# A change to a kernel

A Trainium2 kernel in raw Bass. Each change is traced through the code before it is run; then its result is given, and at the end why.

## The inputs

From the reference program:

~~~python
kernel_name = 'mk_gnn_resnorm_d4_gnn_r32_7fbdf9'
~~~

The reference program's inputs, by name, type and shape:

~~~text
x: float32 [50000, 128]
src: int32 [25000]
dst: int32 [25000]
edge_attr_128: float32 [25000, 128]
edge_attr_2: float32 [25000, 2]
edge_weight: float32 [25000]
node_vec: float32 [50000]
L0_gnn_w_time: float32 [128]
L0_gnn_b_time: float32 [128]
L0_gnn_W_q: float32 [128, 128]
L0_gnn_b_q: float32 [128]
L0_gnn_W_k: float32 [128, 128]
L0_gnn_b_k: float32 [128]
L0_gnn_W_v: float32 [128, 128]
L0_gnn_b_v: float32 [128]
L0_gnn_W_e: float32 [256, 128]
L0_gnn_W_skip: float32 [128, 128]
L0_gnn_b_skip: float32 [128]
L1_gnn_W1: float32 [128, 128]
L1_gnn_b1: float32 [128]
L1_gnn_Wr1: float32 [128, 128]
L1_gnn_br1: float32 [128]
L1_gnn_W2: float32 [128, 128]
L1_gnn_b2: float32 [128]
L1_gnn_Wr2: float32 [128, 128]
L1_gnn_br2: float32 [128]
L1_gnn_W3: float32 [128, 128]
L1_gnn_b3: float32 [128]
L2_gnn_W1_0: float32 [128, 128]
L2_gnn_W2_0: float32 [128, 128]
L2_gnn_W3_0: float32 [128, 128]
L2_gnn_W1_1: float32 [128, 128]
L2_gnn_W2_1: float32 [128, 128]
L2_gnn_W3_1: float32 [128, 128]
L3_gnn_w_edge: float32 [2, 2]
L3_gnn_w_attn: float32 [1, 258]
L3_gnn_w_e2n: float32 [128, 2]
~~~

## The kernel

This version passes the check below. Parts that the changes do not touch are left out, as marked.

~~~python
from contextlib import ExitStack
import numpy as np
import concourse.bass as bass
from concourse import mybir
F32 = mybir.dt.float32
BF16 = mybir.dt.bfloat16
I32 = mybir.dt.int32
ALU = mybir.AluOpType
ACT = mybir.ActivationFunctionType
AX = mybir.AxisListType
N = 50000
E = 25000
D = 128
P = 128
TILES = 196
SLOTS = TILES * P
K = 4
# ... lines 18 to 31 left out
EPS = 1e-5
# ... lines 33 to 39 left out
        self.sem, self.base, self.step, self.kind = sem, base, step, kind
    def at(self, events):
        return events * self.step + self.base
# ... lines 43 to 46 left out
        self.sem = ctx.enter_context(nc.semaphore(name))
        self.count = 0
    def one(self):
        self.count += 1
        return self.sem
    def so_far(self):
        return self.count
def graph_kernel(nc, a, out):
    ctx = ExitStack()
    with ctx:
# ... lines 57 to 60 left out
        def sb(name, shape, dt=F32, c=ctx):
            return c.enter_context(nc.sbuf_tensor(fresh(name), shape, dt))
# ... lines 63 to 108 left out
        def chunk(k):
            return slice(k * P, (k + 1) * P)
        ident = sb("ident", [P, P])
# ... lines 112 to 133 left out
        steps_v = Steps(nc, ctx, "vector_steps")
# ... lines 135 to 145 left out
        def settled(dve):
            dve.wait_ge(steps_v.sem, steps_v.so_far())
        w_first = sb("w_first", [P, D])
        b3_mid = sb("b3_mid", [P, K, D])
# ... lines 150 to 174 left out
        to_load += [(b3_mid[:, k, :], a["L1_gnn_b3"].partition_broadcast(P)) for k in range(K)]
# ... lines 176 to 191 left out
        with nc.Block() as block:
            @block.gpsimd
            def _(pool):
                for m in (ident, ident_b):
# ... lines 196 to 199 left out
                for m in (ident, ident_b):
# ... lines 201 to 207 left out
        with ExitStack() as st:
# ... lines 209 to 324 left out
            with ps, nc.Block() as block:
# ... lines 326 to 336 left out
                def _(pe):
                    pe.matmul(tot_ps[:, 0:HI], ones[:, :], count[:, 0, :], start=True, stop=True)
                    pe.matmul(pre_ps[:, 0:HI], above[:, :], count[:, 0, :], start=True, stop=True).then_inc(turned.sem, 1)
                    for c, w in CH:
                        mm = pe.transpose(tr_ps[1][0:w, chunk(c)], count[:, 1, c * P:c * P + w], ident[:, :])
                    mm.then_inc(turned.sem, 1)
                    pe.wait_ge(turned_out.sem, turned_out.at(1))
                    for c, w in CH:
                        mm = pe.transpose(tr_ps[0][0:w, chunk(c)], tail[:, c * P:c * P + w], ident[:, :])
                    mm.then_inc(turned.sem, 1)
                @block.vector
                def _(dve):
# ... lines 349 to 378 left out
                    for s, at in ((1, 2), (0, 3)):
                        dve.wait_ge(turned.sem, turned.at(at))
                        for c, w in CH:
                            dve.tensor_copy(tab[0:w, c, :, s], tr_ps[s][0:w, chunk(c)]).then_inc(steps_v.one(), 1)
# ... lines 383 to 405 left out
            with ps, nc.Block() as block:
# ... lines 407 to 504 left out
                def _(pe):
                    pe.matmul(run_ps[:, 0:HI], ident[:, :], start[:, :], start=True, stop=True, skip_group_check=True).then_inc(turned.sem, 1)
                    for t in range(TILES + 2):
                        if t < TILES:
# ... lines 509 to 518 left out
                            pe.matmul(r_ps[t % 2][:, 0:P], colb[:, (t // K) % 2, t % K, :], ident[:, :], start=True, stop=True).then_inc(along.sem, 1)
# ... lines 520 to 542 left out
        def line_up(pe, to, values):
            pe.transpose(to[0:ROWS, 0:P], values[:, 0::2], ident[:, :])
            return pe.transpose(to[0:ROWS, P:LONG], values[:, 1::2], ident[:, :])
        def line_back(pe, to, lines):
            pe.transpose(to[:, 0:ROWS], lines[:, 0:P], ident[0:ROWS, 0:ROWS])
            return pe.transpose(to[:, P:P + ROWS], lines[:, P:LONG], ident[0:ROWS, 0:ROWS])
        def put_back(dve, to, made):
            dve.tensor_copy(to[:, 0::2], made[:, 0:ROWS]).then_inc(steps_v.one(), 1)
            dve.tensor_copy(to[:, 1::2], made[:, P:P + ROWS]).then_inc(steps_v.one(), 1)
        def carry_pe(pe, o_ps, source, ways, col, shift, first):
            pe.wait_ge(lined_out.sem, lined_out.at(first + 1))
            for v in range(ways):
                mm = pe.matmul(o_ps[0:1, v * P:v * P + ROWS], source[:, v, col:col + 1], ident[0:ROWS, 0:ROWS], start=True, stop=True)
# ... lines 556 to 608 left out
        with ExitStack() as st:
# ... lines 610 to 619 left out
            with ExitStack() as ps, nc.Block() as block:
# ... lines 621 to 633 left out
                def _(pe):
# ... lines 635 to 638 left out
                    pe.matmul(o_ps[0:1, 0:ROWS], node[:, 1:2], ident[0:ROWS, 0:ROWS], start=True, stop=True)
                    pe.matmul(o_ps[0:1, P:P + ROWS], node[:, LONG:LONG + 1], ident[0:ROWS, 0:ROWS], start=True, stop=True).then_inc(lined.sem, 1)
# ... lines 641 to 644 left out
                    pe.matmul(o_ps[0:1, 0:ROWS], least[:, 0:1], ident[0:ROWS, 0:ROWS], start=True, stop=True)
                    pe.matmul(o_ps[0:1, P:P + ROWS], least[:, 1:2], ident[0:ROWS, 0:ROWS], start=True, stop=True)
# ... lines 647 to 690 left out
        with ExitStack() as st:
# ... lines 692 to 716 left out
            with ExitStack() as ps, nc.Block() as block:
# ... lines 718 to 765 left out
                def _(pe):
                    pe.wait_ge(consts.sem, consts.at(1))
                    for it in range(GROUPS + 4):
                        n = it
                        if n < GROUPS:
                            for j in range(3):
# ... lines 772 to 777 left out
                                for k in range(K):
                                    rows = xd[:, n % SX, k, :] if j == 2 else xm[:, n % SE, k, j * D:(j + 1) * D]
                                    mm = pe.transpose(x_ps[j][:, chunk(k)], rows, ident[:, :])
# ... lines 781 to 794 left out
                        if 0 <= n < GROUPS:
# ... lines 796 to 799 left out
                            for k in range(K):
                                mm = pe.matmul(al_ps[n % 2][:, 2 * k:2 * k + 2], prod_t[:, n % 2, chunk(k)], halves[:, :], start=True, stop=True)
                            mm.then_inc(dotted.sem, 1)
                @block.scalar
                def _(act):
                    act.wait_ge(consts.sem, consts.at(1))
                    for it in range(GROUPS + 4):
                        n = it
                        if n < GROUPS:
# ... lines 809 to 811 left out
                            act.activation(turns[:, n % 2, :], arg[:, n % 2, :], ACT.Identity, bias=round_up[:, 0:1], scale=float(1 / (2 * np.pi))).then_inc(turns_ready.sem, 1)
# ... lines 813 to 833 left out
                        if 0 <= n < GROUPS:
# ... lines 835 to 837 left out
                            act.activation(q_t[:, n % 2, :], q_ps[:, :], ACT.Identity, bias=b_q[:, 0:1]).then_inc(q_ready.sem, 1)
                        n = it - 3
                        if 0 <= n < GROUPS:
# ... lines 841 to 843 left out
                            act.activation(v_t[:, n % 3, :], kv_ps[n % 2][:, :], ACT.Identity, bias=b_v[:, 0:1]).then_inc(v_ready.sem, 1)
                @block.vector
                def _(dve):
# ... lines 847 to 856 left out
                    def prepare():
                        dve.tensor_tensor(w_first[:, :], w_first[:, :], ident[:, :], ALU.add).then_inc(steps_v.one(), 1)
                        dve.tensor_scalar(centre[:, :], ident[:, :], -1.0 / D, None, ALU.add).then_inc(steps_v.one(), 1)
                        settled(dve)
                        for j, source in enumerate((w_first[:, :], b_first[:, :], b3_mid[:, 0, :], weights["L1_gnn_W3"][:, :], a0[:, 0, :])):
# ... lines 862 to 873 left out
                        dve.tensor_scalar(b3_mid[:, :, :], b3_mid[:, :, :], row_sum[:, 2:3], None, ALU.subtract).then_inc(steps_v.one(), 1)
                        settled(dve)
                        dve.tensor_copy(row_f[:, B_THIRD, :], b3_mid[0:3, 0, :]).then_inc(steps_v.one(), 1)
# ... lines 877 to 887 left out
                        dve.tensor_scalar(row_left[:, :, :], row_parts[:, 0, :, :], ident[0:3, 0:1], None, ALU.mult).then_inc(steps_v.one(), 1)
                        for j in (1, 2):
                            settled(dve)
                            dve.scalar_tensor_tensor(row_left[:, :, :], row_parts[:, j, :, :], ident[0:3, j:j + 1], row_left[:, :, :], ALU.mult, ALU.add).then_inc(steps_v.one(), 1)
# ... lines 892 to 942 left out
        with ExitStack() as st:
# ... lines 944 to 948 left out
            with ExitStack() as ps, nc.Block() as block:
# ... lines 950 to 960 left out
                def _(pe):
                    pe.transpose(w_ps[:, 0:D], weights["L2_gnn_W3_0"][:, :], ident[:, :]).then_inc(w_turned.sem, 1)
# ... lines 963 to 1009 left out
        with ExitStack() as st:
# ... lines 1011 to 1024 left out
            with ExitStack() as ps, nc.Block() as block:
# ... lines 1026 to 1047 left out
                def _(pe):
                    for n in range(GROUPS):
# ... lines 1050 to 1053 left out
                        for k in range(K):
                            pe.matmul(y_ps[n % 3][:, chunk(k)], xd_in[:, n % SG, chunk(k)], w_first[:, :], start=False, stop=False)
                        pe.wait_ge(scanned.sem, scanned.at(n + 1))
                        for k in range(K):
                            mm = pe.matmul(y_ps[n % 3][:, chunk(k)], agg_t[:, n % 3, chunk(k)], centre[:, :], start=False, stop=k == K - 1)
                        mm.then_inc(made_y.sem, 1)
                @block.scalar
                def _(act):
                    for it in range(GROUPS + 2):
# ... lines 1063 to 1067 left out
                        if n < GROUPS:
# ... lines 1069 to 1071 left out
                            act.activation(flat(sq[:, n % 2, :, :]), y_ps[n % 3][:, :], ACT.Square).then_inc(squared.sem, 1)
                @block.vector
                def _(dve):
                    for it in range(GROUPS + 3):
# ... lines 1076 to 1079 left out
                            dve.tensor_tensor(v_in[:, s, :], v_in[:, s, :], attn_b[:, s, :], ALU.mult).then_inc(weighted.sem, 1)
                            if n >= 3:
                                dve.wait_ge(made_y.sem, made_y.at(n - 2))
                            dve.wait_ge(weighted.sem, weighted.at(n + 1))
                            if n >= 1:
                                dve.wait_ge(scanned.sem, scanned.at(n))
                            dve.tensor_tensor_scan(agg_t[:, n % 3, :], cont_g[:, s, :], v_in[:, s, :],
                                                   agg_t[:, (n - 1) % 3, G - 1:G] if n else 0.0, ALU.mult, ALU.add).then_inc(scanned.sem, 1)
                        n = it - 1
                        if 0 <= n < GROUPS:
                            dve.wait_ge(squared.sem, squared.at(n + 1))
                            if n >= 2:
                                dve.wait_ge(rooted.sem, rooted.at(n - 1))
                            dve.tensor_reduce(ss[:, n % 2, :], sq[:, n % 2, :, :], AX.X, ALU.add).then_inc(steps_v.one(), 1)
                            settled(dve)
                            dve.tensor_scalar(ss[:, n % 2, :], ss[:, n % 2, :], 1.0 / D, EPS, ALU.mult, ALU.add).then_inc(spread_ready.sem, 1)
                        n = it - 2
                        if 0 <= n < GROUPS:
                            dve.wait_ge(rooted.sem, rooted.at(n + 1))
                            dve.reciprocal(inv[:, n % 2, :], inv[:, n % 2, :]).then_inc(steps_v.one(), 1)
                            if n >= 3:
                                dve.wait_ge(x1_out[n % 3].sem, x1_out[n % 3].at(n // 3))
                            settled(dve)
                            dve.tensor_tensor(x1[:, n % 3, :, :], y_ps[n % 3][:, :].rearrange("p (k d) -> p k d", k=K),
                                              inv[:, n % 2, :].unsqueeze(2).to_broadcast([P, K, D]), ALU.mult).then_inc(x1_ready.sem, 1)
            retire([(s, GROUPS) for s in (weighted, scanned, made_y, squared, x1_ready)])
            for s in (spread_ready, rooted):
# ... lines 1107 to 1113 stand in the diff
        steps_n = Steps(nc, ctx, "dense_steps")
        with ExitStack() as st:
            x = sb("x_n", [P, 6, K, D], F32, st)
            x_t = sb("x_t_n", [P, 2, G], F32, st)
            x1 = sb("x1_n", [P, 2, K, D], F32, st)
            y2 = sb("y2_n", [P, 6, K, D], F32, st)
            y2_t = sb("y2_t_n", [P, 4, G], F32, st)
            g1_s = sb("g1_s_n", [P, 2, G], F32, st)
            g1_t = sb("g1_t_n", [P, 3, G], F32, st)
            sq1 = sb("sq1_n", [P, K, D], F32, st)
            sq2 = sb("sq2_n", [P, K, D], F32, st)
            half_u = sb("half_u", [P, K, D], F32, st)
            u = sb("u_n", [P, 3, K, D], F32, st)
            lk = sb("lk_n", [P, 2, K, D], F32, st)
            x2s = sb("x2s_n", [P, 2, K, D], F32, st)
            g1o = sb("g1o_n", [P, 2, K, D], F32, st)
            dotw = sb("dotw_n", [P, K, D], F32, st)
            dotk = sb("dotk_n", [P, 2, K], F32, st)
            x4 = sb("x4_n", [P, 3, K, D], F32, st)
            ss1 = sb("ss1_n", [P, K], F32, st)
            ss2 = sb("ss2_n", [P, 5, K], F32, st)
            stats = sb("stats_n", [P, K, 6], F32, st)
            moments = sb("moments_n", [P, 2, K, 2], F32, st)
            spread = sb("spread_n", [P, 2, 3, K], F32, st)
            inv = sb("inv_n", [P, 2, 3, K], F32, st)
            inv_2 = sb("inv_2", [P, 4, K], F32, st)
# ... lines 1140 to 1157 left out
            def nodes_of(table, g):
                at = min((g - GROUPS + FILLED) * G, N - G)
# ... lines 1160 to 1186 left out
            def dense_pe(pe, it):
                g = it - 1
                if 0 <= g < NG:
# ... lines 1190 to 1193 left out
                    for k in range(K):
                        mm = pe.matmul(nm_ps[g % 2][:, chunk(k)], x_t[:, g % 2, chunk(k)], w_first[:, :], start=False, stop=k == K - 1)
                    mm.then_inc(made_1.sem, 1)
                g = it
                if g < NG:
# ... lines 1199 to 1201 left out
                    for k in range(K):
                        mm = pe.transpose(nx_ps[:, chunk(k)], x[:, g % 6, k, :], ident[:, :])
                    mm.then_inc(turned_x.sem, 1)
                g = it - 3
                if 0 <= g < NG:
# ... lines 1207 to 1211 left out
                    for k in range(K):
                        mm = pe.transpose(ny_ps[:, chunk(k)], y2[:, g % 6, k, :], ident[:, :])
# ... lines 1214 to 1221 left out
                if 0 <= g < NG:
# ... lines 1223 to 1225 left out
                    if edge(g):
                        for k in range(K):
                            mm = pe.matmul(nu_ps[g % 2][:, chunk(k)], g1_t[:, g % 3, chunk(k)], weights["L2_gnn_W3_1"][:, :], start=True, stop=True)
                    else:
                        for k in range(K):
                            pe.matmul(nu_ps[g % 2][:, chunk(k)], y2_t[:, g % 4, chunk(k)], w_under[:, :], start=k == 0, stop=False, skip_group_check=True)
                        for k in range(K):
                            mm = pe.matmul(nu_ps[g % 2][:, chunk(k)], g1_t[:, g % 3, chunk(k)], w_over[:, :], start=False, stop=k == K - 1, skip_group_check=True)
                    mm.then_inc(made_3.sem, 1)
                    if edge(g):
                        pe.wait_ge(yt_ready.sem, yt_ready.at(min(g + 4, NG)))
                        for k in range(K):
                            mm = pe.transpose(ny_ps[:, chunk(k)], g1_t[:, g % 3, chunk(k)], ident[:, :])
                        mm.then_inc(turned_g.sem, 1)
            def dense_act(act, it):
# ... lines 1241 to 1244 left out
                if 0 <= g < NG:
                    act.wait_ge(made_1.sem, made_1.at(g + 1))
                    for k in range(K):
                        made = act.activation(sq1[:, k, :], nm_ps[g % 2][:, chunk(k)], ACT.Square, accum_out=ss1[:, k:k + 1])
                    made.then_inc(squared_1.sem, 1)
# ... lines 1250 to 1256 left out
                if 0 <= g < NG:
# ... lines 1258 to 1264 left out
                    act.activation(sq2[:, :, :], y2[:, g % 6, :, :], ACT.Square).then_inc(squared_2.sem, 1)
# ... lines 1266 to 1279 left out
                if 0 <= g < NG:
# ... lines 1281 to 1284 left out
                    if edge(g):
# ... lines 1286 to 1288 left out
                        for k in range(K):
                            made = act.activation(g1o[:, g % 2, k, :], ny_ps[:, chunk(k)], ACT.Copy, scale=inv_2[:, g % 4, k:k + 1])
                        made.then_inc(g1o_ready.sem, 1)
                g = it - 9
                if GROUPS <= g < NG:
# ... lines 1294 to 1297 left out
                    for k in range(K):
                        made = act.activation(x4[:, m % 3, k, :], u[:, g % 3, k, :], ACT.Identity,
                                              bias=shift[:, g % 2, k:k + 1], scale=inv[:, (it - 1) % 2, 1, k:k + 1])
                    made.then_inc(normed.sem, 1)
            def dense_dve(dve, it):
# ... lines 1303 to 1306 left out
                if 0 <= g < NG:
                    dve.wait_ge(leaked.sem, leaked.at(g + 1))
                    dve.tensor_tensor(flat(half_u[:, :, :]), nu_ps[g % 2][:, :], flat(lk[:, g % 2, :, :]), ALU.max).then_inc(halved.sem, 1)
                    factor = EPS if edge(g) else EPS * EPS
                    dve.tensor_scalar(rest[:, :], ss2[:, g % 5, :], factor / D, factor * EPS, ALU.mult, ALU.add).then_inc(own.one(), 1)
# ... lines 1312 to 1316 left out
                    for k in range(K):
                        dve.bn_stats(stats[:, k, :], u[:, g % 3, k, :]).then_inc(own.one(), 1)
# ... lines 1319 to 1321 left out
                    for k in range(K):
                        dve.bn_aggr(moments[:, g % 2, k, :], stats[:, k, :]).then_inc(own.one(), 1)
# ... lines 1324 to 1335 left out
                elif GROUPS <= g < NG:
                    dve.wait_ge(squared_2.sem, squared_2.at(g - 5))
                    for k in range(K):
                        made = dve.scalar_tensor_tensor(y2[:, g % 6, k, :], nm_ps[g % 2][:, chunk(k)], inv[:, now, 0, k:k + 1], b3_mid[:, k, :], ALU.mult, ALU.add)
                    made.then_inc(y2_ready.sem, 1)
# ... lines 1341 to 1347 left out
                if 0 <= g < NG:
                    dve.scalar_tensor_tensor(spread[:, now, 1, :], moments[:, g % 2, :, 1], 1.0 if edge(g) else 1.0 + EPS, rest[:, :], ALU.mult, ALU.add).then_inc(own.one(), 1)
# ... lines 1350 to 1353 left out
                if 0 <= g < GROUPS:
# ... lines 1355 to 1357 left out
                    dve.tensor_tensor(y2[:, g % 6, :, :], x1[:, g % 2, :, :], b3_mid[:, :, :], ALU.add).then_inc(y2_ready.sem, 1)
# ... lines 1359 to 1383 left out
                if 0 <= g < NG:
                    dve.wait_ge(squared_1.sem, squared_1.at(g + 1))
                    dve.tensor_scalar(spread[:, now, 0, :], ss1[:, :], 1.0 / D, EPS, ALU.mult, ALU.add).then_inc(own.one(), 1)
                g = it - 3
                if 0 <= g < GROUPS:
                    dve.wait_ge(summed_2.sem, summed_2.at(g + 1))
                    dve.tensor_scalar(spread[:, now, 2, :], ss2[:, g % 5, :], 1.0 / D, EPS, ALU.mult, ALU.add).then_inc(own.one(), 1)
# ... lines 1391 to 1461 left out
                    act.activation(scale[:, :], scale[:, :], ACT.Sqrt).then_inc(weighed.sem, 1)
                @block.vector
                def _(dve):
                    dve.tensor_copy(row_i[:, :], look[:, :, 0]).then_inc(steps_v.one(), 1)
                    dve.tensor_tensor(scale[:, :], deg[:, :], look[:, :, 1], ALU.mult).then_inc(steps_v.one(), 1)
                    dve.tensor_scalar(no_row[:, :], look[:, :, 0], float(NONE), None, ALU.is_ge).then_inc(steps_v.one(), 1)
                    settled(dve)
                    dve.tensor_single_scalar(part_of[:, 0, :], row_i[:, :], 2, ALU.logical_shift_right).then_inc(steps_v.one(), 1)
                    dve.tensor_single_scalar(part_of[:, 1, :], row_i[:, :], 9, ALU.logical_shift_right).then_inc(steps_v.one(), 1)
                    dve.tensor_single_scalar(part_of[:, 2, :], row_i[:, :], K - 1, ALU.bitwise_and).then_inc(steps_v.one(), 1)
                    settled(dve)
                    dve.tensor_single_scalar(part_of[:, 0, :], part_of[:, 0, :], P - 1, ALU.bitwise_and).then_inc(steps_v.one(), 1)
                    settled(dve)
                    dve.tensor_copy(lane_of[:, :], part_of[:, 0, :]).then_inc(turned_out.sem, 1)
                    dve.tensor_copy(split_of[:, :, :], part_of[:, 1:3, :]).then_inc(steps_v.one(), 1)
                    dve.reciprocal(scale[:, :], scale[:, :]).then_inc(weighed.sem, 1)
                    dve.scalar_tensor_tensor(src_row[:, :], no_row[:, :], lane[:, 0:1], look[:, :, 0], ALU.mult, ALU.add).then_inc(steps_v.one(), 1)
                    settled(dve)
                    dve.scalar_tensor_tensor(src_tile[:, :], split_of[:, 0, :], float(K), split_of[:, 1, :], ALU.mult, ALU.add).then_inc(steps_v.one(), 1)
                    dve.wait_ge(turned.sem, turned.at(1))
                    dve.tensor_copy(lane_l[:, :], p_ps[0:ROWS, 0:LONG]).then_inc(turned_out.sem, 1)
                    dve.wait_ge(weighed.sem, weighed.at(2))
                    settled(dve)
            for s, n in ((once_out, 1), (turned, 1), (turned_out, 2)):
                s.spent(n)
            retire([(weighed, 2)])
# ... lines 1488 to 1494 stand in the diff
            gs_f = sb("gs_f", [P, G], F32, st_f)
# ... lines 1496 to 1506 stand in the diff
            fa_ps, fm_ps, fg_ps, fn_ps = (bank(st_f, name) for name in ("fa_ps", "fm_ps", "fg_ps", "fn_ps"))
            fx_in = [signal(f"fx_in{s}", 16) for s in range(3)]
            fx_out = [signal(f"fx_out{s}", 16) for s in range(2)]
            f_turned_x, f_xt, f_made_1, f_squared_1, f_spread_1, f_rooted_1 = (
                signal("f_" + name) for name in ("turned_x", "xt", "made_1", "squared_1", "spread_1", "rooted_1"))
            f_y2, f_squared_2, f_summed_2, f_turned_y, f_yt, f_made_2, f_sloped = (
                signal("f_" + name) for name in ("y2", "squared_2", "summed_2", "turned_y", "yt", "made_2", "sloped"))
# ... lines 1514 to 1526 stand in the diff
                j = node_of(T, 21)
                if j >= 0:
                    sp.wait_ge(f_rows.sem, f_rows.at(j + 1))
                    sp.dma_start(filled_rows(out, j), x4_f[:, j % 2, :, :]).then_inc(fx_out[j % 2].sem, 16)
            def fill_pe(pe, T):
                j = node_of(T, 2)
                if j >= 0:
                    pe.wait_ge(f_xt.sem, f_xt.at(j + 1))
                    if j >= 1:
                        pe.wait_ge(f_y2.sem, f_y2.at(j))
                    pe.matmul(fm_ps[:, :], ones_b[:, :], row_three[:, B_FIRST, :, :].rearrange("p k d -> p (k d)"), start=True, stop=False)
                    for k in range(K):
                        mm = pe.matmul(fm_ps[:, chunk(k)], xt_f[:, chunk(k)], w_first[:, :], start=False, stop=k == K - 1)
                    mm.then_inc(f_made_1.sem, 1)
                j = node_of(T, 9)
                if j >= 0:
                    pe.wait_ge(f_yt.sem, f_yt.at(j + 1))
                    if j >= 1:
                        pe.wait_ge(f_g1.sem, f_g1.at(j))
                    pe.matmul(fg_ps[:, :], weights["L2_gnn_W3_0"][:, :], yt_f[:, :], start=True, stop=True).then_inc(f_made_2.sem, 1)
                j = node_of(T, 12)
                if j >= 0:
                    pe.wait_ge(f_g1.sem, f_g1.at(j + 1))
                    if j >= 1:
                        pe.wait_ge(f_halved.sem, f_halved.at(j))
                    for k in range(K):
                        mm = pe.matmul(fn_ps[:, chunk(k)], gt_f[:, chunk(k)], weights["L2_gnn_W3_1"][:, :], start=True, stop=True)
                    mm.then_inc(f_made_3.sem, 1)
# ... lines 1555 to 1569 stand in the diff
            def fill_act_early(act, T):
                j = node_of(T, 8)
                if j >= 0:
                    act.wait_ge(f_turned_y.sem, f_turned_y.at(j + 1))
                    if j >= 1:
                        act.wait_ge(f_made_2.sem, f_made_2.at(j))
                    act.copy(yt_f[:, :], fa_ps[:, :]).then_inc(f_yt.sem, 1)
                j = node_of(T, 1)
                if j >= 0:
                    act.wait_ge(f_turned_x.sem, f_turned_x.at(j + 1))
                    if j >= 1:
                        act.wait_ge(f_made_1.sem, f_made_1.at(j))
                    act.copy(xt_f[:, :], fa_ps[:, :]).then_inc(f_xt.sem, 1)
            def fill_act(act, T):
                j = node_of(T, 3)
                if j >= 0:
                    act.wait_ge(f_made_1.sem, f_made_1.at(j + 1))
                    if j >= 1:
                        act.wait_ge(f_spread_1.sem, f_spread_1.at(j))
                    for k in range(K):
                        made = act.activation(sq1_f[:, k, :], fm_ps[:, chunk(k)], ACT.Square, accum_out=ss1_f[:, k:k + 1])
                    made.then_inc(f_squared_1.sem, 1)
                j = node_of(T, 6)
                if j >= 0:
# ... lines 1594 to 1600 stand in the diff
                    if j >= 1:
                        act.wait_ge(f_g1.sem, f_g1.at(j))
                    act.activation(gs_f[:, :], fg_ps[:, :], ACT.Copy, scale=SLOPE).then_inc(f_sloped.sem, 1)
                j = node_of(T, 13)
                if j >= 0:
                    act.wait_ge(f_made_3.sem, f_made_3.at(j + 1))
                    if j >= 1:
                        act.wait_ge(f_halved.sem, f_halved.at(j))
                    act.activation(flat(lk_f[:, :, :]), fn_ps[:, :], ACT.Copy, scale=SLOPE).then_inc(f_leaked.sem, 1)
                j = node_of(T, 17)
                if j >= 0:
                    act.wait_ge(f_spread_2.sem, f_spread_2.at(j + 1))
                    act.activation(sp2_f[:, :], sp2_f[:, :], ACT.Sqrt).then_inc(f_rooted_2.sem, 1)
                j = node_of(T, 20)
                if j >= 0:
                    act.wait_ge(f_shift.sem, f_shift.at(j + 1))
# ... lines 1617 to 1623 stand in the diff
                if j >= 0:
                    act.wait_ge(f_spread_1.sem, f_spread_1.at(j + 1))
                    act.activation(sp1_f[:, :], sp1_f[:, :], ACT.Sqrt).then_inc(f_rooted_1.sem, 1)
            def fill_dve(dve, T):
                j = node_of(T, 4)
                if j >= 0:
                    dve.wait_ge(f_squared_1.sem, f_squared_1.at(j + 1))
                    dve.tensor_scalar(sp1_f[:, :], ss1_f[:, :], 1.0 / D, EPS, ALU.mult, ALU.add).then_inc(f_spread_1.sem, 1)
                j = node_of(T, 5)
                if j >= 0:
# ... lines 1634 to 1651 stand in the diff
                    if j >= 1:
                        dve.wait_ge(f_made_3.sem, f_made_3.at(j))
                    dve.tensor_tensor(gt_f[:, :], fg_ps[:, :], gs_f[:, :], ALU.max).then_inc(f_g1.sem, 1)
                j = node_of(T, 14)
# ... lines 1656 to 1675 stand in the diff
                    if j >= 2:
                        dve.wait_ge(f_rows.sem, f_rows.at(j - 1))
                    dve.reciprocal(inv2_f[:, j % 2, :], sp2_f[:, :]).then_inc(steps_v.one(), 1)
                    settled(dve)
                    dve.scalar_tensor_tensor(shift_f[:, j % 2, :], mom_f[:, j % 2, :, 0], -1.0, inv2_f[:, j % 2, :], ALU.mult, ALU.mult).then_inc(f_shift.sem, 1)
            def all_filled(sp):
                for s in range(2):
                    sp.wait_ge(fx_out[s].sem, fx_out[s].at(len(range(s, FILLED, 2))))
            SC, SM, SL = 7, 6, 8
            c_in = [signal(f"c_in{s}", 16) for s in range(SC)]
            c_gathered = [signal(f"c_gathered{s}", 16, "pool_queue") for s in range(SC)]
            own_in = [signal(f"own_in{s}", 16) for s in range(SM)]
            flag_in = [signal(f"flag_in{s}", 16) for s in range(SL)]
            x2_in = [signal(f"x2_in{s}", 16) for s in range(SM)]
            c_out = [signal(f"c_out{s}", 16) for s in range(3)]
            m_out = [signal(f"m_out{s}", 16) for s in range(3)]
            prepared, term_ready, turned_c, scanned_c, turned_c_out = (signal(s) for s in ("prepared", "term_ready", "turned_c", "scanned_c", "turned_c_out"))
            made_z, made_m, z_read, m_ready, row_ready = (signal(s) for s in ("made_z", "made_m", "z_read", "m_ready", "row_ready"))
            turned_own, own_ready, sloped_z = signal("turned_own"), signal("own_ready"), signal("sloped_z")
            u_ready, squared_u, summed_u = signal("u_ready"), signal("squared_u"), signal("summed_u")
            turned_x3, x3_ready, dotted_x3, dots_out = signal("turned_x3"), signal("x3_ready"), signal("dotted_x3"), signal("dots_out")
            shifted = signal("shifted")
            def uses(s, ways):
                return len(range(s, GROUPS, ways))
            def conv_gather(pool, table, bound, xg, base, freed):
                for n in range(GROUPS):
                    s = n % SC
                    if base:
                        pool.wait_ge(c_in[s].sem, c_in[s].at(n // SC + 1))
                    elif n >= SC:
                        pool.wait_ge(freed.sem, freed.at(n - SC + 1))
                    for k in range(K):
                        t = n * K + k
                        pool.indirect_dma_start(
# ... lines 1710 to 1725 left out
            def conv_hidden(part, table, bound, base_d, m_in_d, w_side, w_main, b_row, br_all, m_to, r_to):
                tag = f"c{part + 1}"
                with ExitStack() as st:
# ... lines 1729 to 1736 left out
                    with ExitStack() as ps, nc.Block() as block:
                        t_ps, m_ps = bank(ps, f"t_ps_{tag}"), bank(ps, f"m_ps_{tag}")
                        z_ps = [bank(ps, f"z_ps{s}_{tag}") for s in range(2)]
                        BASE = part * STEPS_H
# ... lines 1741 to 1763 left out
                        def conv_pe(pe, it):
                            n = it - 4
                            if 0 <= n < GROUPS:
# ... lines 1767 to 1770 left out
                                for k in range(K):
                                    mm = pe.matmul(z_ps[n % 2][:, chunk(k)], agg_t[:, n % 2, chunk(k)], weights[w_main][:, :], start=False, stop=k == K - 1)
                                mm.then_inc(made_z.sem, 1)
                            n = it - 3
                            if 0 <= n < GROUPS:
# ... lines 1776 to 1778 left out
                                for k in range(K):
                                    mm = pe.matmul(m_ps[:, chunk(k)], term_t[:, n % 2, chunk(k)], weights[w_side][:, :], start=True, stop=True)
                                mm.then_inc(made_m.sem, 1)
                            n = it - 1
                            if 0 <= n < GROUPS:
# ... lines 1784 to 1786 left out
                                for k in range(K):
                                    mm = pe.transpose(t_ps[:, chunk(k)], term[:, n % 3, k, :], ident[:, :])
                                mm.then_inc(turned_c.sem, 1)
                            fill_pe(pe, BASE + it)
                        def conv_act(act, it):
# ... lines 1792 to 1807 left out
                            if n < GROUPS:
# ... lines 1809 to 1812 left out
                                for k in range(K):
                                    made = act.activation(term[:, n % 3, k, :], xg[:, s, k, :], ACT.Copy, scale=scale[:, n * K + k:n * K + k + 1])
                                made.then_inc(prepared.sem if m_in is not None else term_ready.sem, 1)
# ... lines 1816 to 1832 left out
                        def _(sp):
                            for it in range(-6, STEPS_H):
# ... lines 1835 to 1842 left out
                        def _(pe):
                            for it in range(STEPS_H):
                                conv_pe(pe, it)
                        @block.scalar
                        def _(act):
                            for it in range(STEPS_H):
                                conv_act(act, it)
                        @block.vector
                        def _(dve):
                            for it in range(STEPS_H):
# ... lines 1853 to 1864 left out
            with ExitStack() as st:
# ... lines 1866 to 1877 left out
                with ExitStack() as ps, nc.Block() as block:
                    t_ps = [bank(ps, f"t_ps{s}_c3") for s in range(2)]
                    z_ps = [bank(ps, f"z_ps{s}_c3") for s in range(2)]
                    BASE = 2 * STEPS_H
# ... lines 1882 to 1899 left out
                    def third_pe(pe, it):
                        n = it - 3
                        if 0 <= n < GROUPS:
# ... lines 1903 to 1906 left out
                            for k in range(K):
                                mm = pe.matmul(z_ps[n % 2][:, chunk(k)], agg_t[:, n % 2, chunk(k)], w3_mid[:, :], start=False, stop=k == K - 1)
                            mm.then_inc(made_z.sem, 1)
                        n = it - 1
                        if 0 <= n < GROUPS:
# ... lines 1912 to 1914 left out
                            for k in range(K):
                                mm = pe.transpose(t_ps[n % 2][:, chunk(k)], term[:, n % 3, k, :], ident[:, :])
                            mm.then_inc(turned_c.sem, 1)
                        fill_pe(pe, BASE + it)
                    def third_act(act, it):
                        fill_act_early(act, BASE + it)
                        n = it - 7
                        if 0 <= n < GROUPS:
# ... lines 1923 to 1925 left out
                            for k in range(K):
                                made = act.activation(x2[:, n % 3, k, :], u[:, n % 4, k, :], ACT.Copy, scale=inv[:, n % 2, k:k + 1])
                            made.then_inc(row_ready.sem, 1)
                        fill_act(act, BASE + it)
                        n = it
                        if n < GROUPS:
# ... lines 1932 to 1935 left out
                            for k in range(K):
                                made = act.activation(term[:, n % 3, k, :], xg[:, s, k, :], ACT.Copy, scale=scale[:, n * K + k:n * K + k + 1])
                            made.then_inc(prepared.sem, 1)
# ... lines 1939 to 1945 left out
                        if 0 <= n < GROUPS:
# ... lines 1947 to 1949 left out
                            act.activation(sq[:, n % 2, :, :], u[:, n % 4, :, :], ACT.Square).then_inc(squared_u.sem, 1)
                    def third_dve(dve, it):
# ... lines 1952 to 1959 left out
                        if 0 <= n < GROUPS:
# ... lines 1961 to 1965 left out
                            dve.tensor_scalar(ss[:, n % 2, :], ss[:, n % 2, :], 1.0 / D, EPS, ALU.mult, ALU.add).then_inc(spread_ready.sem, 1)
# ... lines 1967 to 1980 left out
                    def _(sp):
                        for it in range(-4, STEPS_T):
# ... lines 1983 to 1989 left out
                    def _(pe):
                        for it in range(STEPS_T):
                            third_pe(pe, it)
                    @block.scalar
                    def _(act):
                        for it in range(STEPS_T):
                            third_act(act, it)
                    @block.vector
                    def _(dve):
                        for it in range(STEPS_T):
# ... lines 2000 to 2006 left out
            def conv_edges(part, table, base_d, own_d, w_main, w_own, final):
                tag = f"c{part + 1}"
                with ExitStack() as st:
# ... lines 2010 to 2028 left out
                    with ExitStack() as ps, nc.Block() as block:
# ... lines 2030 to 2034 left out
                        if not final:
                            BASE = 2 * STEPS_H + STEPS_T
                        STEPS = STEPS_F if final else STEPS_E
# ... lines 2038 to 2065 left out
                        def conv_pe(pe, it):
                            n = it - 3
                            if 0 <= n < GROUPS:
# ... lines 2069 to 2071 left out
                                for k in range(K):
                                    pe.matmul(z_ps[n % 2][:, chunk(k)], own_t[:, n % 3, chunk(k)], weights[w_own][:, :], start=k == 0, stop=False, skip_group_check=True)
                                pe.wait_ge(scanned_c.sem, scanned_c.at(n + 1))
                                for k in range(K):
                                    mm = pe.matmul(z_ps[n % 2][:, chunk(k)], agg_t[:, n % 2, chunk(k)], weights[w_main][:, :], start=False, stop=k == K - 1, skip_group_check=True)
                                mm.then_inc(made_z.sem, 1)
                            n = it - 7
                            if final and 0 <= n < GROUPS:
# ... lines 2080 to 2082 left out
                                for k in range(K):
                                    mm = pe.transpose(x_ps[:, chunk(k)], to[:, n % 3, k, :], ident[:, :])
                                mm.then_inc(turned_x3.sem, 1)
                            n = it - 1
                            if 0 <= n < GROUPS:
# ... lines 2088 to 2090 left out
                                for k in range(K):
                                    mm = pe.transpose(t_ps[n % TB][:, chunk(k)], term[:, n % 3, k, :], ident[:, :])
                                mm.then_inc(turned_c.sem, 1)
                            n = it
                            if n < GROUPS:
# ... lines 2096 to 2098 left out
                                for k in range(K):
                                    mm = pe.transpose(o_ps[:, chunk(k)], own[:, n % SM, k, :], ident[:, :])
                                mm.then_inc(turned_own.sem, 1)
                            n = it - 9
                            if final and 0 <= n < GROUPS:
# ... lines 2104 to 2106 left out
                                for k in range(K):
                                    mm = pe.matmul(d_ps[:, 2 * k:2 * k + 2], x3_t[:, n % 2, chunk(k)], a_cols[:, :], start=True, stop=True)
# ... lines 2109 to 2111 left out
                        def conv_act(act, it):
# ... lines 2113 to 2139 left out
                            if final and 0 <= n < GROUPS:
# ... lines 2141 to 2144 left out
                                for k in range(K):
                                    made = act.activation(to[:, n % 3, k, :], u[:, n % 3, k, :], ACT.Identity,
                                                          bias=shift[:, n % 2, k:k + 1], scale=inv[:, n % 2, k:k + 1])
                                made.then_inc(row_ready.sem, 1)
# ... lines 2149 to 2151 left out
                            if n < GROUPS:
                                act.wait_ge(prepared.sem, prepared.at(n + 1))
                                for k in range(K):
                                    made = act.activation(term[:, n % 3, k, :], term[:, n % 3, k, :], ACT.Copy, scale=inv_deg[:, n * K + k:n * K + k + 1])
                                made.then_inc(term_ready.sem, 1)
                        def conv_dve(dve, it):
# ... lines 2158 to 2189 left out
                            if 0 <= n < GROUPS and final:
# ... lines 2191 to 2198 left out
                                for k in range(K):
                                    dve.bn_stats(stats[:, k, :], u[:, n % 3, k, :]).then_inc(steps_v.one(), 1)
                                settled(dve)
                                for k in range(K):
                                    dve.bn_aggr(moments[:, n % 2, k, :], stats[:, k, :]).then_inc(steps_v.one(), 1)
# ... lines 2204 to 2206 left out
                                dve.tensor_scalar(spread[:, n % 2, :], moments[:, n % 2, :, 1], EPS, None, ALU.add).then_inc(spread_ready.sem, 1)
# ... lines 2208 to 2242 left out
        with ExitStack() as st:
# ... lines 2244 to 2260 left out
            with ExitStack() as ps, nc.Block() as block:
# ... lines 2262 to 2280 left out
                def _(pe):
                    line_up(pe, l_ps[0][:, 0:LONG], attn_in[:, 2, :]).then_inc(lined.sem, 1)
                    carry_pe(pe, o_ps[0], seen, 1, 0, 1, 0)
                    for t in range(TILES):
# ... lines 2285 to 2288 left out
                        pe.matmul(p_ps[t % 4][:, 0:TILES], one_hot[:, (t // K) % 3, chunk(t % K)], attn_in[:, 1, :], start=True, stop=True).then_inc(picks.sem, 1)
# ... lines 2290 to 2360 left out
        with ExitStack() as st:
# ... lines 2362 to 2372 left out
            x4 = sb("x4_f", [P, SF, K, D], F32, st)
# ... lines 2374 to 2376 left out
            with ExitStack() as ps, nc.Block() as block:
# ... lines 2378 to 2400 left out
                def _(pe):
                    pe.wait_ge(once_in.sem, once_in.at(1))
                    pe.transpose(f_ps[0][0:2, 0:P], e2n_cols[:, :], ident[:, :]).then_inc(turned.sem, 1)
                    pe.wait_ge(results.sem, results.at(1))
                    for n in range(GROUPS):
# ... lines 2406 to 2408 left out
                        for k in range(K):
                            mm = pe.matmul(f_ps[n % 3][:, chunk(k)], mean_in[:, n % SF, chunk(k)], e2n[:, :], start=True, stop=True)
                        mm.then_inc(made_f.sem, 1)
                @block.scalar
                def _(act):
                    for it in range(GROUPS + 1):
# ... lines 2415 to 2419 left out
                        if n < GROUPS:
# ... lines 2421 to 2423 left out
                            act.activation(sq[:, n % 2, :, :], y[:, n % 3, :, :], ACT.Square).then_inc(squared_u.sem, 1)
                @block.vector
                def _(dve):
# ... lines 2427 to 2434 left out
                    for it in range(GROUPS + 2):
# ... lines 2436 to 2442 left out
                        if 0 <= n < GROUPS:
# ... lines 2444 to 2448 left out
                            dve.tensor_scalar(ss[:, n % 2, :], ss[:, n % 2, :], 1.0 / D, EPS, ALU.mult, ALU.add).then_inc(spread_ready.sem, 1)
# ... lines 2450 to 2460 left out
def kernel(**inputs):
# ... lines 2462 to 2467 left out
    for name, x in inputs.items():
        x = np.ascontiguousarray(np.asarray(x).T if name in _TURNED else x)
# ... lines 2470 to 2475 left out
~~~

## The check

Each version is built for the chip and then run in the instruction-level simulator with its race detector on. The run must end, and the outputs must be finite and agree with the reference within bounds. A version can fail by a data race, a semaphore race, a deadlock, NaN or inf, wrong values, a read of memory that it has not written, or a refusal by the build. The simulator fills memory that was never written with NaN and refuses most reads of bytes that still belong to an earlier tile.

## Change 1, to the kernel above

~~~diff
--- before.py
+++ after.py
@@ -1107,7 +1107,7 @@
                 s.spent(GROUPS)
             retire([(g_in[s], 5 * shares(s, SG)) for s in range(SG)] + [(x1_out[s], shares(s, 3)) for s in range(3)])
         STEPS_H, STEPS_T, STEPS_E, STEPS_F = GROUPS + 6, GROUPS + 8, GROUPS + 5, GROUPS + 11
-        FILLED = (2 * STEPS_H + STEPS_T + STEPS_E - 22) // 4 + 1
+        FILLED = (2 * STEPS_H + STEPS_T + STEPS_E - 22) // 3 + 1
         NN = -(-N // G) - FILLED
         NG = GROUPS + NN
         LAG = 10
@@ -1488,7 +1488,7 @@
         with ExitStack() as st_f:
             x_f = sb("x_f", [P, 3, K, D], F32, st_f)
             xt_f = sb("xt_f", [P, G], F32, st_f)
-            y2_f = sb("y2_f", [P, 3, K, D], F32, st_f)
+            y2_f = sb("y2_f", [P, 4, K, D], F32, st_f)
             yt_f = sb("yt_f", [P, G], F32, st_f)
             sq1_f = sb("sq1_f", [P, K, D], F32, st_f)
             sq2_f = sb("sq2_f", [P, K, D], F32, st_f)
@@ -1496,11 +1496,11 @@
             gt_f = sb("gt_f", [P, G], F32, st_f)
             lk_f = sb("lk_f", [P, K, D], F32, st_f)
             half_f = sb("half_f", [P, K, D], F32, st_f)
-            u_f = sb("u_f", [P, 2, K, D], F32, st_f)
+            u_f = sb("u_f", [P, 3, K, D], F32, st_f)
             x4_f = sb("x4_f", [P, 2, K, D], F32, st_f)
             ss1_f, sp1_f, inv1_f = (sb(name, [P, K], F32, st_f) for name in ("ss1_f", "sp1_f", "inv1_f"))
             ss2_f, sp2_f = (sb(name, [P, K], F32, st_f) for name in ("ss2_f", "sp2_f"))
-            rest_f = sb("rest_f", [P, 3, K], F32, st_f)
+            rest_f = sb("rest_f", [P, 4, K], F32, st_f)
             stats_f = sb("stats_f", [P, K, 6], F32, st_f)
             mom_f = sb("mom_f", [P, 2, K, 2], F32, st_f)
             inv2_f, shift_f = sb("inv2_f", [P, 2, K], F32, st_f), sb("shift_f", [P, 2, K], F32, st_f)
@@ -1514,13 +1514,12 @@
             f_g1, f_made_3, f_leaked, f_halved, f_u, f_spread_2, f_rooted_2, f_shift, f_rows = (
                 signal("f_" + name) for name in ("g1", "made_3", "leaked", "halved", "u", "spread_2", "rooted_2", "shift", "rows"))
             def node_of(T, phase):
-                j, late = divmod(T - phase, 4)
+                j, late = divmod(T - phase, 3)
                 return j if late == 0 and 0 <= j < FILLED else -1
             def filled_rows(table, j):
                 return table[j * G:(j + 1) * G, :].rearrange("(p k) d -> p k d", k=K)
             def fill_sp(sp, T):
-                j = 0 if T == 0 else max(node_of(T, -3), 0) if node_of(T, -3) > 0 else -1
-                if j >= 0:
+                for j in range(2) if T == 0 else range(node_of(T, -3), node_of(T, -3) + 1) if node_of(T, -3) > 0 else ():
                     if j >= 3:
                         sp.wait_ge(f_turned_x.sem, f_turned_x.at(j - 2))
                     sp.dma_start(x_f[:, j % 3, :, :], filled_rows(a["x"], j)).then_inc(fx_in[j % 3].sem, 16)
@@ -1555,15 +1554,15 @@
                 j = node_of(T, 7)
                 if j >= 0:
                     pe.wait_ge(f_y2.sem, f_y2.at(j + 1))
-                    pe.wait_ge(f_xt.sem, f_xt.at(min(j + 2, FILLED)))
+                    pe.wait_ge(f_xt.sem, f_xt.at(min(j + 3, FILLED)))
                     for k in range(K):
-                        mm = pe.transpose(fa_ps[:, chunk(k)], y2_f[:, j % 3, k, :], ident[:, :])
+                        mm = pe.transpose(fa_ps[:, chunk(k)], y2_f[:, j % 4, k, :], ident[:, :])
                     mm.then_inc(f_turned_y.sem, 1)
                 j = node_of(T, 0)
                 if j >= 0:
                     pe.wait_ge(fx_in[j % 3].sem, fx_in[j % 3].at(j // 3 + 1))
-                    if j >= 2:
-                        pe.wait_ge(f_yt.sem, f_yt.at(j - 1))
+                    if j >= 3:
+                        pe.wait_ge(f_yt.sem, f_yt.at(j - 2))
                     for k in range(K):
                         mm = pe.transpose(fa_ps[:, chunk(k)], x_f[:, j % 3, k, :], ident[:, :])
                     mm.then_inc(f_turned_x.sem, 1)
@@ -1594,7 +1593,7 @@
                     act.wait_ge(f_y2.sem, f_y2.at(j + 1))
                     if j >= 1:
                         act.wait_ge(f_summed_2.sem, f_summed_2.at(j))
-                    act.activation(sq2_f[:, :, :], y2_f[:, j % 3, :, :], ACT.Square).then_inc(f_squared_2.sem, 1)
+                    act.activation(sq2_f[:, :, :], y2_f[:, j % 4, :, :], ACT.Square).then_inc(f_squared_2.sem, 1)
                 j = node_of(T, 10)
                 if j >= 0:
                     act.wait_ge(f_made_2.sem, f_made_2.at(j + 1))
@@ -1617,7 +1616,7 @@
                     if j >= 2:
                         act.wait_ge(fx_out[j % 2].sem, fx_out[j % 2].at(j // 2))
                     for k in range(K):
-                        made = act.activation(x4_f[:, j % 2, k, :], u_f[:, j % 2, k, :], ACT.Identity,
+                        made = act.activation(x4_f[:, j % 2, k, :], u_f[:, j % 3, k, :], ACT.Identity,
                                               bias=shift_f[:, j % 2, k:k + 1], scale=inv2_f[:, j % 2, k:k + 1])
                     made.then_inc(f_rows.sem, 1)
                 j = node_of(T, 4)
@@ -1634,18 +1633,18 @@
                     dve.wait_ge(f_rooted_1.sem, f_rooted_1.at(j + 1))
                     dve.reciprocal(inv1_f[:, :], sp1_f[:, :]).then_inc(steps_v.one(), 1)
                     settled(dve)
-                    if j >= 3:
-                        dve.wait_ge(f_turned_y.sem, f_turned_y.at(j - 2))
-                        dve.wait_ge(f_squared_2.sem, f_squared_2.at(j - 2))
+                    if j >= 4:
+                        dve.wait_ge(f_turned_y.sem, f_turned_y.at(j - 3))
+                        dve.wait_ge(f_squared_2.sem, f_squared_2.at(j - 3))
                     for k in range(K):
-                        made = dve.scalar_tensor_tensor(y2_f[:, j % 3, k, :], fm_ps[:, chunk(k)], inv1_f[:, k:k + 1], b3_mid[:, k, :], ALU.mult, ALU.add)
+                        made = dve.scalar_tensor_tensor(y2_f[:, j % 4, k, :], fm_ps[:, chunk(k)], inv1_f[:, k:k + 1], b3_mid[:, k, :], ALU.mult, ALU.add)
                     made.then_inc(f_y2.sem, 1)
                 j = node_of(T, 7)
                 if j >= 0:
                     dve.wait_ge(f_squared_2.sem, f_squared_2.at(j + 1))
                     dve.tensor_reduce(ss2_f[:, :], sq2_f[:, :, :], AX.X, ALU.add).then_inc(f_summed_2.sem, 1)
                     dve.wait_ge(f_summed_2.sem, f_summed_2.at(j + 1))
-                    dve.tensor_scalar(rest_f[:, j % 3, :], ss2_f[:, :], EPS * EPS / D, EPS * EPS * EPS, ALU.mult, ALU.add).then_inc(steps_v.one(), 1)
+                    dve.tensor_scalar(rest_f[:, j % 4, :], ss2_f[:, :], EPS * EPS / D, EPS * EPS * EPS, ALU.mult, ALU.add).then_inc(steps_v.one(), 1)
                 j = node_of(T, 11)
                 if j >= 0:
                     dve.wait_ge(f_sloped.sem, f_sloped.at(j + 1))
@@ -1656,20 +1655,20 @@
                 if j >= 0:
                     dve.wait_ge(f_leaked.sem, f_leaked.at(j + 1))
                     dve.tensor_tensor(flat(half_f[:, :, :]), fn_ps[:, :], flat(lk_f[:, :, :]), ALU.max).then_inc(f_halved.sem, 1)
-                    if j >= 2:
-                        dve.wait_ge(f_rows.sem, f_rows.at(j - 1))
+                    if j >= 3:
+                        dve.wait_ge(f_rows.sem, f_rows.at(j - 2))
                     dve.wait_ge(f_halved.sem, f_halved.at(j + 1))
-                    dve.tensor_tensor(u_f[:, j % 2, :, :], y2_f[:, j % 3, :, :], half_f[:, :, :], ALU.add).then_inc(f_u.sem, 1)
+                    dve.tensor_tensor(u_f[:, j % 3, :, :], y2_f[:, j % 4, :, :], half_f[:, :, :], ALU.add).then_inc(f_u.sem, 1)
                     dve.wait_ge(f_u.sem, f_u.at(j + 1))
                     for k in range(K):
-                        dve.bn_stats(stats_f[:, k, :], u_f[:, j % 2, k, :]).then_inc(steps_v.one(), 1)
+                        dve.bn_stats(stats_f[:, k, :], u_f[:, j % 3, k, :]).then_inc(steps_v.one(), 1)
                 j = node_of(T, 16)
                 if j >= 0:
                     settled(dve)
                     for k in range(K):
                         dve.bn_aggr(mom_f[:, j % 2, k, :], stats_f[:, k, :]).then_inc(steps_v.one(), 1)
                     settled(dve)
-                    dve.scalar_tensor_tensor(sp2_f[:, :], mom_f[:, j % 2, :, 1], 1.0 + EPS, rest_f[:, j % 3, :], ALU.mult, ALU.add).then_inc(f_spread_2.sem, 1)
+                    dve.scalar_tensor_tensor(sp2_f[:, :], mom_f[:, j % 2, :, 1], 1.0 + EPS, rest_f[:, j % 4, :], ALU.mult, ALU.add).then_inc(f_spread_2.sem, 1)
                 j = node_of(T, 19)
                 if j >= 0:
                     dve.wait_ge(f_rooted_2.sem, f_rooted_2.at(j + 1))
~~~

### Trace

1. Hunks in diff order.
- `FILLED` divisor 4 to 3.
- `y2_f` 3 to 4 slots.
- `u_f` 2 to 3 slots; `rest_f` 3 to 4 slots.
- `node_of` period 4 to 3; `fill_sp` issues two loads at T=0.
- PE phase 7: `f_xt` count `j + 2` to `j + 3`, `y2_f[:, j % 4]`; phase 0: `f_yt` wait from j>=3 at `j - 2`. Bank `fa_ps`.
- ACT phase 6 reads `y2_f` modulo 4; phase 20 reads `u_f` modulo 3.
- DVE phase 5: `y2_f` modulo 4, waits at `j - 3`; phase 7: `rest_f` modulo 4.
- DVE phase 14: `f_rows` from j>=3 at `j - 2`, new moduli; phase 16: `rest_f[:, j % 4, :]`.
- Not altered: `xt_f`, `yt_f`, `sp1_f`, `ss2_f`, `sp2_f`, `stats_f`, `mom_f`, `inv2_f`, `shift_f`, the four banks.

2. Counts. GROUPS = 49 if a group is 512 edges (25000/512 rounded up). STEPS_H = 55, STEPS_T = 57, STEPS_E = 54; 110+57+54 = 221, less 22 is 199. FILLED goes from 49+1 = 50 to 66+1 = 67. The last node's phase 21 falls at T = 198+21 = 219, inside 0..220. NN = 98-67 = 31, and `nodes_of` starts at 67*512 for g = 49, so no row group is lost between the two parts.

3. Loads. T=0 gives j = 0 and 1; T=3 gives `node_of(3, -3)` = 2; T=6 gives 3, waiting `f_turned_x.at(1)`, which is slot 0's reader, node 0. At T=-3 the value is 0 and the range is empty. Slots hold.

4. Does `fa_ps` get overwritten before it is read out? On PE x(j) stands at T=3j and y(j) at 3j+7, so the order is x0, x1, x2 (T=6), y0 (T=7), x3 (T=9), y1 (T=10). y0 waits `f_xt.at(3)`, the copies of x0 to x2. x3 waits `f_yt.at(1)`, the copy of y0. x1 at T=3 has no wait of its own, but phase 2 of node 0 at T=2 already waited `f_xt.at(1)`. At the tail the `min` holds the count at 67. The bank is safe.

5. Can the tighter waits lock up? PE at T=3j+7 now needs ACT's phase 1 of node j+2, also T=3j+7. That copy needs `f_turned_x` from T=3j+6 and `f_made_1.at(j+2)` from PE phase 2 of node j+1 at 3j+5, both earlier. PE phase 2 of node j at 3j+2 needs `f_y2.at(j)` from DVE phase 5 of node j-1, also T=3j+2; that needs `f_rooted_1.at(j)` from ACT at 3j+1. Neither producer looks forward to the waiting PE instruction. The convolution's own waits around them are partly left out; no cycle is visible.

6. First half buffers. `fm_ps` is freed by `f_y2.at(j)`, whose chain passes through `f_squared_1`. `ss1_f` at 3j+3 waits `f_spread_1.at(j)`, made at 3j+1. `sp1_f` is written at 3j+4 while node j-1's reciprocal ran at 3j+2, followed by `settled`. `y2_f` slot j%4 is rewritten at 3j+5: PE and ACT readers of node j-4 are covered by `at(j - 3)`, and DVE's phase 14 of node j-4 ran at 3j+2 and was awaited through `f_u`.

7. Middle buffers. `fg_ps` at 3j+9 waits `f_g1.at(j)`, made at 3j+8. `gt_f` at 3j+11 waits `f_made_3.at(j)` from 3j+9. `fn_ps` and `lk_f` wait `f_halved.at(j)` from 3j+11. `u_f` slot j%3 is rewritten at 3j+14 after `f_rows.at(j - 2)`, node j-3's row from ACT at 3j+11. `rest_f` is written at 3j+7 and read at 3j+16; its slot is reused at 3j+19. These are consistent.

8. `stats_f`: filled at 3j+14, read at 3j+16, refilled at 3j+17; closed by the `settled` after `bn_aggr`.

9. `sp2_f` is one slot of [P, K]. Is its lifetime shorter than three steps? It is written in phase 16 by `dve.scalar_tensor_tensor(sp2_f[:, :], ... ).then_inc(f_spread_2.sem, 1)`, rooted in place in ACT phase 17, and read in phase 19 by `dve.reciprocal(inv2_f[:, j % 2, :], sp2_f[:, :])`. The life is 16 to 19, exactly three steps. At the old period 4, node j+1 wrote at 4j+20, after the read at 4j+19. Now node j+1's phase 16 is T=3j+19, the same T as node j's phase 19.

10. In `fill_dve` the block for 16 stands before the block for 19. At T=19 (first convolution, BASE 0): phase 16 is node 1 and writes node 1's unrooted spread into `sp2_f`; phase 19 is node 0, waits `f_rooted_2.at(1)`, satisfied since ACT's T=17 step, and reads `sp2_f`. Node 0's root is gone before anyone inverted it.

11. Does any line order these accesses? Between the phase 16 write and the reciprocal, DVE waits only `f_rooted_2.at(j + 1)` and, for j>=2, `f_rows.at(j - 1)`. Neither depends on node j+1's spread, whose increment goes to `f_spread_2`; `settled` watches only `steps_v` and comes after the reciprocal. This is a read on the same engine of bytes just written, with no wait. The Trainium skill's VectorE page says the drain does not make a same-engine read-after-write safe without a semaphore.

12. The other engine: ACT's phase 17 for node 1 waits only `f_spread_2.at(2)`, which DVE has raised at the write, then runs `act.activation(sp2_f[:, :], sp2_f[:, :], ACT.Sqrt)`. No wait makes it follow node 0's reciprocal, so ACT may write `sp2_f` while DVE reads it. The ACT order at T=20 is only loop position, not a wait on that read.

13. Consequence on values: `inv2_f` for node 0 would be built from node 1's spread, rooted or not, so output rows would be wrong as well. All of nodes 0 to 65 meet this.

14. `mom_f`, two slots: node j is read by the shift at 3j+19 and its slot rewritten at 3j+22, later in DVE's queue. Nothing worse than step 9 there.

15. Weighing. The `y2_f`, `u_f`, `rest_f` and `fa_ps` rework is consistent; `sp2_f` kept one slot for a life equal to the new period. Its unordered accesses are met at T=19 of the first convolution, long before outputs are compared, on every schedule. With the race detector on, a data race on `sp2_f` is expected to be reported first; wrong values would be the next failure behind it.

Verdict before the run: it fails with a data race (chance of passing: 3 in 100).

### Result

The version failed with a data race.

~~~text
RaceCondition: Single-core race (core 0)
READ(sp2_f) without proper synchronization with prior op WRITE(sp2_f) which is DVE instruction #5021, but this READ is only synchronized with DVE instructions through #5020.
Prior Instruction I-29835 : DVE TensorScalarPtr wait:S[vector_steps]>=1078 out=[dt.float32@sp2_f_set:[[4, 128], [1, 4]]] in=[dt.float32@mom_f_set+9:[[16, 128], [2, 4]], 1.00001, dt.float32@rest_f_set+4:[[16, 128], [1, 4]]] op0=AluOpType.mult reverse0=False op1=AluOpType.add reverse1=False apply_transpose=False is_tensor_scalar_addr=False is_scalar_tensor_tensor=True is_tensor_tensor_scan=False negate_second_output=False  update:S[normed]++1
Current Instruction I-29837 : DVE Reciprocal wait:S[lo_ready]>=344 out=[dt.float32@inv2_f_set:[[8, 128], [1, 4]]] in=[dt.float32@sp2_f_set:[[4, 128], [1, 4]]]  update:S[vector_steps]++1
~~~

## Trying a fix

Steps 9 to 11 found this. I-29835, reading `rest_f_set+4` and `mom_f_set+9`, is node 1's phase 16 write, #5021; I-29837 is node 0's reciprocal, synchronized only to #5020. Two slots of `sp2_f` separate them. `mom_f` lost its `f_rows` cover too, so phase 16 waits `f_shift`.

~~~diff
--- before.py
+++ after.py
@@ -1500,5 +1500,5 @@
             x4_f = sb("x4_f", [P, 2, K, D], F32, st_f)
             ss1_f, sp1_f, inv1_f = (sb(name, [P, K], F32, st_f) for name in ("ss1_f", "sp1_f", "inv1_f"))
-            ss2_f, sp2_f = (sb(name, [P, K], F32, st_f) for name in ("ss2_f", "sp2_f"))
+            ss2_f, sp2_f = sb("ss2_f", [P, K], F32, st_f), sb("sp2_f", [P, 2, K], F32, st_f)
             rest_f = sb("rest_f", [P, 4, K], F32, st_f)
             stats_f = sb("stats_f", [P, K, 6], F32, st_f)
@@ -1610,5 +1610,5 @@
                 if j >= 0:
                     act.wait_ge(f_spread_2.sem, f_spread_2.at(j + 1))
-                    act.activation(sp2_f[:, :], sp2_f[:, :], ACT.Sqrt).then_inc(f_rooted_2.sem, 1)
+                    act.activation(sp2_f[:, j % 2, :], sp2_f[:, j % 2, :], ACT.Sqrt).then_inc(f_rooted_2.sem, 1)
                 j = node_of(T, 20)
                 if j >= 0:
@@ -1665,9 +1665,11 @@
                 j = node_of(T, 16)
                 if j >= 0:
+                    if j >= 2:
+                        dve.wait_ge(f_shift.sem, f_shift.at(j - 1))
                     settled(dve)
                     for k in range(K):
                         dve.bn_aggr(mom_f[:, j % 2, k, :], stats_f[:, k, :]).then_inc(steps_v.one(), 1)
                     settled(dve)
-                    dve.scalar_tensor_tensor(sp2_f[:, :], mom_f[:, j % 2, :, 1], 1.0 + EPS, rest_f[:, j % 4, :], ALU.mult, ALU.add).then_inc(f_spread_2.sem, 1)
+                    dve.scalar_tensor_tensor(sp2_f[:, j % 2, :], mom_f[:, j % 2, :, 1], 1.0 + EPS, rest_f[:, j % 4, :], ALU.mult, ALU.add).then_inc(f_spread_2.sem, 1)
                 j = node_of(T, 19)
                 if j >= 0:
@@ -1675,5 +1677,5 @@
                     if j >= 2:
                         dve.wait_ge(f_rows.sem, f_rows.at(j - 1))
-                    dve.reciprocal(inv2_f[:, j % 2, :], sp2_f[:, :]).then_inc(steps_v.one(), 1)
+                    dve.reciprocal(inv2_f[:, j % 2, :], sp2_f[:, j % 2, :]).then_inc(steps_v.one(), 1)
                     settled(dve)
                     dve.scalar_tensor_tensor(shift_f[:, j % 2, :], mom_f[:, j % 2, :, 0], -1.0, inv2_f[:, j % 2, :], ALU.mult, ALU.mult).then_inc(f_shift.sem, 1)
~~~

Node j writes its slot at T=3j+16, ACT roots it at 3j+17 and DVE reads it at 3j+19; node j+2 returns only at 3j+22, after `settled` has covered that read. The extra `f_shift` wait counts increments from 3j+13 and earlier, so it cannot lock. `sp2_f` grows by 16 bytes per partition. The remaining risk is a second fault in left-out convolution lines or counts, hidden until now. Chance of passing: 85 in 100.

The patched version passed the check.

The pass confirms that a two-slot `sp2_f` cures the fault; the patched version was not run on a chip. Period 3 and `FILLED` 67 stay, for 16 more bytes per partition. The `f_shift` wait is not proven by this run. It repeats an order that printed waits already give: the first `settled(dve)` of phase 16 waits for node j's `bn_stats`, which DVE issues after node j-2's shift. No other place is seen to need mending.

## Why change 1 failed

Where DVE or ACT makes the last read or the next write, as here, a slot must be read for the last time, with a wait or an explicit drain in between, before its next writer runs. The message shows the breach: node 0's read is synchronized only through the instruction before node 1's write. At period 4 the next write came at T=4j+20, behind node j's reciprocal at 4j+19 and its `settled(dve)`. A chip is not safe either: in program order node 0's root is overwritten before it is read.

The trace in hindsight. Steps 9 to 11 decided it, and the run of the failing version bears them out. The recounts agree: 221 steps, `FILLED` 67, last phase 21 at T = 219.

Step 12's second pair, ACT's root for node 1 against node 0's reciprocal, is ordered by no printed wait of the failing code; some convolution waits are left out there, and the message does not name that pair. In the patched version neighbouring nodes use different slots, and node j+2, the next in the same slot, is written after a `settled` that covers node j's reciprocal. Step 13's wrong values follow from program order only, since a stale read, which step 11 leaves open, could still find node 0's root; no run showed them.

Step 5 rested partly on left-out convolution waits. The patched version, which keeps the same counts, shows no deadlock and no race in the other buffers in the simulator.

To carry over. When a pipeline's period is shortened, compare each buffer's life in steps with the new period times its number of slots. A longer life needs another slot, or phases moved so that the life is shorter. Where the two are equal, the last reader must come before the next writer in the same step; where it does not, reorder the two or give the buffer another slot. Where DVE or ACT makes the last read or the next write, a shorter life included, check that a wait, direct or through a chain of waits, or an explicit drain orders the last read before the next write.
